# Routing of padding rows in the expert output scatter: spare rows in `y_rows`, no bounds check, destinations computed one tile earlier

A Trainium2 kernel in raw Bass, reviewed for correctness before it was run.

## The reference

~~~python
import numpy as np
import jax
import jax.numpy as jnp
def _softmax(x, axis=-1):
    return jax.nn.softmax(x, axis=axis)
def _gelu(x):
    return jax.nn.gelu(x, approximate=True)
def _silu(x):
    return jax.nn.silu(x)
def _sigmoid(x):
    return jax.nn.sigmoid(x)
def _layernorm(x, axis=-1, eps=1e-05):
    m = jnp.mean(x, axis=axis, keepdims=True)
    v = jnp.var(x, axis=axis, keepdims=True)
    return (x - m) / jnp.sqrt(v + eps)
def _scatter_add(tgt, idx, src, axis=0):
    return tgt.at[idx].add(src)
def _segment_sum(src, seg, n):
    return jax.ops.segment_sum(src, seg, n)
kernel_name = 'mk_seq_preln_d1_jaxref_r4_ac9fea'
def setup_inputs(seed: int=0):
    np.random.seed(seed)
    _w = jnp.asarray
    def _L0_attn_setup():
        import jax, jax.numpy as jnp
        import numpy as np
        MODEL_DIM = 256
        NUM_HEADS = 16
        HEAD_DIM = MODEL_DIM // NUM_HEADS
        WINDOW_SIZE = 64
        BATCH = 1
        SEQ_LEN = 1024
        def local_causal_bias(seq_len, window_size, dtype):
            i = jnp.arange(seq_len)[:, None]
            j = jnp.arange(seq_len)[None, :]
            allowed = (j <= i) & (j > i - window_size)
            neg_inf = jnp.array(-jnp.inf, dtype=dtype)
            return jnp.where(allowed, jnp.array(0.0, dtype=dtype), neg_inf)
        key = jax.random.key(seed)
        k_h, k_q, k_k, k_v, k_o = jax.random.split(key, 5)
        s = 1.0 / np.sqrt(MODEL_DIM)
        hidden = jax.random.normal(k_h, (BATCH, SEQ_LEN, MODEL_DIM), dtype=jnp.float32)
        Wq = jax.random.normal(k_q, (MODEL_DIM, MODEL_DIM), dtype=jnp.float32) * s
        Wk = jax.random.normal(k_k, (MODEL_DIM, MODEL_DIM), dtype=jnp.float32) * s
        Wv = jax.random.normal(k_v, (MODEL_DIM, MODEL_DIM), dtype=jnp.float32) * s
        Wo = jax.random.normal(k_o, (MODEL_DIM, MODEL_DIM), dtype=jnp.float32) * s
        return {'hidden': hidden, 'Wq': Wq, 'Wk': Wk, 'Wv': Wv, 'Wo': Wo}
    _L0_attn_in = _L0_attn_setup()
    def _L0_ffn_setup():
        import jax, jax.numpy as jnp
        import numpy as np
        H = 256
        I = 128
        E = 8
        K = 2
        SI = I * 2
        B, S = (2, 256)
        def _mlp(x, gw, uw, dw):
            return jax.nn.silu(x @ gw.T) * (x @ uw.T) @ dw.T
        key = jax.random.key(seed)
        ks = jax.random.split(key, 9)
        s = 0.02
        return {'x': jax.random.normal(ks[0], (B, S, H), jnp.float32), 'gate_w': jax.random.normal(ks[1], (E, H), jnp.float32) * s, 'lb_bias': jnp.zeros((E,), jnp.float32), 'expert_gate_w': jax.random.normal(ks[2], (E, I, H), jnp.float32) * s, 'expert_up_w': jax.random.normal(ks[3], (E, I, H), jnp.float32) * s, 'expert_down_w': jax.random.normal(ks[4], (E, H, I), jnp.float32) * s, 'shared_gate_w': jax.random.normal(ks[5], (SI, H), jnp.float32) * s, 'shared_up_w': jax.random.normal(ks[6], (SI, H), jnp.float32) * s, 'shared_down_w': jax.random.normal(ks[7], (H, SI), jnp.float32) * s}
    _L0_ffn_in = _L0_ffn_setup()
    _d = {'L0_attn_hidden': _L0_attn_in['hidden'], 'L0_attn_Wq': _L0_attn_in['Wq'], 'L0_attn_Wk': _L0_attn_in['Wk'], 'L0_attn_Wv': _L0_attn_in['Wv'], 'L0_attn_Wo': _L0_attn_in['Wo'], 'L0_ffn_gate_w': _L0_ffn_in['gate_w'], 'L0_ffn_lb_bias': _L0_ffn_in['lb_bias'], 'L0_ffn_expert_gate_w': _L0_ffn_in['expert_gate_w'], 'L0_ffn_expert_up_w': _L0_ffn_in['expert_up_w'], 'L0_ffn_expert_down_w': _L0_ffn_in['expert_down_w'], 'L0_ffn_shared_gate_w': _L0_ffn_in['shared_gate_w'], 'L0_ffn_shared_up_w': _L0_ffn_in['shared_up_w'], 'L0_ffn_shared_down_w': _L0_ffn_in['shared_down_w']}
    _x0 = _d['L0_attn_hidden']
    _d['L0_attn_hidden'] = jax.random.normal(jax.random.fold_in(jax.random.key(seed), 1), (4, 1024, 256), dtype=_x0.dtype)
    del _x0
    return _d
def reference(L0_attn_hidden, L0_attn_Wq, L0_attn_Wk, L0_attn_Wv, L0_attn_Wo, L0_ffn_gate_w, L0_ffn_lb_bias, L0_ffn_expert_gate_w, L0_ffn_expert_up_w, L0_ffn_expert_down_w, L0_ffn_shared_gate_w, L0_ffn_shared_up_w, L0_ffn_shared_down_w):
    def _L0_attn_ref(hidden, Wq, Wk, Wv, Wo):
        import jax, jax.numpy as jnp
        import numpy as np
        MODEL_DIM = 256
        NUM_HEADS = 16
        HEAD_DIM = MODEL_DIM // NUM_HEADS
        WINDOW_SIZE = 64
        BATCH = 1
        SEQ_LEN = 1024
        def local_causal_bias(seq_len, window_size, dtype):
            i = jnp.arange(seq_len)[:, None]
            j = jnp.arange(seq_len)[None, :]
            allowed = (j <= i) & (j > i - window_size)
            neg_inf = jnp.array(-jnp.inf, dtype=dtype)
            return jnp.where(allowed, jnp.array(0.0, dtype=dtype), neg_inf)
        B, S, D = hidden.shape
        def proj(x, W):
            y = jnp.einsum('bsd,ed->bse', x, W)
            return y.reshape(B, S, NUM_HEADS, HEAD_DIM).transpose(0, 2, 1, 3)
        q = proj(hidden, Wq)
        k = proj(hidden, Wk)
        v = proj(hidden, Wv)
        scale = 1.0 / np.sqrt(HEAD_DIM)
        bias = local_causal_bias(S, WINDOW_SIZE, hidden.dtype)
        scores = jnp.einsum('bhqd,bhkd->bhqk', q, k) * scale + bias
        attn = jax.nn.softmax(scores, axis=-1)
        out = jnp.einsum('bhqk,bhkd->bhqd', attn, v)
        out = out.transpose(0, 2, 1, 3).reshape(B, S, D)
        return jnp.einsum('bsd,ed->bse', out, Wo)
    def _L0_ffn_ref(x, gate_w, lb_bias, expert_gate_w, expert_up_w, expert_down_w, shared_gate_w, shared_up_w, shared_down_w):
        import jax, jax.numpy as jnp
        import numpy as np
        H = 256
        I = 128
        E = 8
        K = 2
        SI = I * 2
        B, S = (2, 256)
        def _mlp(x, gw, uw, dw):
            return jax.nn.silu(x @ gw.T) * (x @ uw.T) @ dw.T
        b, s, h = x.shape
        xf = x.reshape(-1, h)
        logits = xf @ gate_w.T + lb_bias
        scores = jax.nn.sigmoid(logits.astype(jnp.float32))
        topw, topi = jax.lax.top_k(scores, K)
        topw = (topw / (topw.sum(-1, keepdims=True) + 1e-08)).astype(x.dtype)
        out = jnp.zeros_like(xf)
        for e in range(E):
            m = topi == e
            sel = m.any(axis=-1)
            cnt = m.sum()
            wmean = (topw * m).sum() / jnp.maximum(cnt, 1).astype(topw.dtype)
            y = _mlp(xf, expert_gate_w[e], expert_up_w[e], expert_down_w[e])
            out = out + jnp.where(sel[:, None], y * wmean, jnp.zeros((), x.dtype))
        out = out.reshape(b, s, h)
        out = out + _mlp(x, shared_gate_w, shared_up_w, shared_down_w)
        return out
    x = L0_attn_hidden
    x = x + _L0_attn_ref(_layernorm(x, axis=-1), L0_attn_Wq, L0_attn_Wk, L0_attn_Wv, L0_attn_Wo)
    x = x + _L0_ffn_ref(_layernorm(x, axis=-1), L0_ffn_gate_w, L0_ffn_lb_bias, L0_ffn_expert_gate_w, L0_ffn_expert_up_w, L0_ffn_expert_down_w, L0_ffn_shared_gate_w, L0_ffn_shared_up_w, L0_ffn_shared_down_w)
    return x
_drawn_inputs = setup_inputs
def setup_inputs(seed=0):
    import zlib
    import numpy as np
    out = dict(_drawn_inputs(seed))
    spreads = {'L0_ffn_lb_bias': (0.0, 0.8)}
    factors = {'L0_ffn_gate_w': 8.0,
     'L0_ffn_expert_gate_w': 6.958,
     'L0_ffn_expert_up_w': 6.864,
     'L0_ffn_expert_down_w': 6.879,
     'L0_ffn_shared_gate_w': 3.461,
     'L0_ffn_shared_up_w': 3.425,
     'L0_ffn_shared_down_w': 3.429}
    for name, (base, spread) in spreads.items():
        noise = np.random.default_rng([zlib.crc32(name.encode()), seed]).standard_normal(out[name].shape)
        drawn = base * np.exp(spread * noise) if base else spread * noise
        out[name] = jnp.asarray(drawn.astype(out[name].dtype))
    for name, factor in factors.items():
        out[name] = (out[name] * factor).astype(out[name].dtype)
    return out
~~~

## The kernel before

This version passed the check below.

Parts that the change does not touch are left out, as marked.

~~~python
from contextlib import ExitStack
import concourse.bass as bass
from concourse import mybir
F32 = mybir.dt.float32
F32R = mybir.dt.float32r
I32 = mybir.dt.int32
BF16 = mybir.dt.bfloat16
ALU = mybir.AluOpType
ACT = mybir.ActivationFunctionType
AX = mybir.AxisListType
P = 128
D = 256
KT = D // P
H, HD = 16, 16
WIN = 64
GT = 256
TPG = GT // P
BPG = GT // WIN
HPT = P // HD
QH = HPT // 2
E = 8
EI = 128
MASKED = -1.0e30
EPS = 1e-5
K = 2
ZR = D + 16
# ... lines 27 to 37 left out
def layer(nc, x, wqkvo, wgate, bias, wffn, identity, consts, out):
    T = x.shape[0]
    NT = T // P
    NG = T // GT
    GPB = 1024 // GT
    XC = 8
    NS = wffn.shape[1] - E
    NTS = expert_tiles(T)
    REGION = T + P
    GA = 5
    NU = 3
    NW = E + NS
    at, NCONST = constants(T)
    with ExitStack() as ctx:
        def sb(name, shape, dt=F32):
            return ctx.enter_context(nc.sbuf_tensor(name, shape, dt))
        def sem(name):
            return ctx.enter_context(nc.semaphore(name))
        def f(ap):
            return ap.bitcast(F32)
        xs = sb("xs", [P, NT, D])
# ... lines 59 to 107 left out
        slot = sb("slot", [P, GPB, K, TPG], I32)
        fill = sb("fill", [P, ZR])
        fill_at = sb("fill_at", [P, E], I32)
        counts = sb("counts", [P, 4, E])
        tile_e, tile_w = sb("tile_e", [P, NTS]), sb("tile_w", [P, NTS])
        NPK = expert_packs(T)
        tile_digits, tile_packs = sb("tile_digits", [P, 8 * NPK]), sb("tile_packs", [P, NPK], I32)
        tile_sums = sb("tile_sums", [P, NPK])
        tile_row = sb("tile_row", [P, NTS + 1], I32)
        dest = sb("dest", [P, 8], I32)
        wD = sb("wD", [P, NS, 2 * P])
# ... lines 119 to 123 left out
        ps = ctx.enter_context(nc.psum_tensor("ps", [P, 8, 512], F32))
        S = [ps[:, 2 * i:2 * i + 2, :] for i in range(2)]
        yo = vm[:, :, :, :, :].rearrange("p a t h d -> p (a t h d)").rearrange("p (b c) -> p b c", b=8)
        vtflat = vt[:, :, :, :, :].rearrange("p a t h d -> p (a t h d)")
        hf = vtflat[:, 0:NU * GT].rearrange("p (a c) -> p a c", a=NU)
# ... lines 129 to 134 left out
        NY = len(ya)
        zin = z[:, :, :, :].rearrange("p g t c -> p (g t) c")
        fit, fit_tiles = probs[:, 0, 0:E], probs[:, 0, E:2 * E]
        e_col, start_col, off_col, row_col, w_col = (probs[:, 0, 16 + i:17 + i] for i in range(5))
        diag = [probs[:, 0, 64 + NTS * i:64 + NTS * (i + 1)] for i in range(3)]
        esc = probs[:, 0, 640:640 + NT * E].rearrange("p (t e) -> p t e", e=E)
        token_sum = probs[:, 0, 896:896 + NT]
        wsum = probs[:, 1, 640:640 + E]
        few = probs[:, 1, 704:704 + E * NT].rearrange("p (e k) -> p e k", e=E)
        def const(name):
            return cst[:, at[name][0]:at[name][0] + at[name][1]]
        s_zt = [sem(f"zT_loaded_{i}") for i in range(5)]
# ... lines 147 to 151 left out
        PV, RT, BANK_A, BANK_B = 4, 5, 6, 7
# ... lines 153 to 156 left out
        LAST = BPG * NG - 1
# ... lines 158 to 197 left out
        s_pl = sem("places_step")
        s_rk, s_cum, s_sl, s_ix, s_sc = (sem("ranking_step"), sem("places_in_psum"), sem("places_copied"),
                                         sem("slots_ready"), [sem(f"rows_scattered_{i}") for i in range(GPB)])
        s_dg, s_tb, s_dw, s_wb = (sem("table_columns"), sem("table_in_psum"), sem("weight_column"), sem("tile_weights_in_psum"))
        s_lgT, s_lgc = sem("logits_by_experts_in_psum"), sem("logits_by_experts_copied")
        s_bc = sem("bias_by_experts")
        s_wD = sem("shared_down_weights_loaded")
        s_cnt, s_fo, s_fill, s_tab, s_tw = (sem("counts_in_psum"), sem("fill_places"), sem("tiles_filled"),
                                            sem("tile_table"), sem("tile_weights"))
        s_zin, s_ysc = [sem(f"rows_loaded_{i}") for i in range(8)], [sem(f"rows_out_{i}") for i in range(8)]
        s_T, s_zh, s_zl = sem("rows_transposed"), sem("rows_hi"), sem("rows_lo")
        s_g1, s_s1, s_h1 = sem("tile_gate_up"), sem("tile_silu"), sem("tile_hidden")
        s_hT, s_hTh, s_hTl = sem("hidden_transposed"), sem("hiddenT_hi"), sem("hiddenT_lo")
        s_d1, s_y1, s_ds = sem("tile_out"), sem("tile_scaled"), sem("tile_places")
        s_ya = [sem(f"expert_rows_{i}") for i in range(NY)]
        s_yy, s_cb = sem("expert_rows_together"), sem("expert_rows_added")
        s_wG = sem("router_weights_split")
        s_esc = sem("router_scores")
        s_rt, s_cs, s_tot = sem("routing_step"), sem("column_sums"), sem("totals_in_psum")
        s_wFh, s_wFl = sem("expert_weights_hi"), sem("expert_weights_lo")
        s_gu, s_sg = sem("gate_up_in_psum"), sem("silu_ready")
        s_hf = sem("hidden_ready")
        s_yd, s_acc, s_out = sem("ffn_out_in_psum"), sem("rows_accumulated"), sem("out_stored")
        z_slots = nc.dram_tensor("z_slots", (E * REGION + P, ZR), F32, kind="Internal").ap()
        y_rows = nc.dram_tensor("y_rows", (K * T, D), F32, kind="Internal").ap()
        zT_dram = nc.dram_tensor("zT_scratch", (NG, P, 2 * KT * GT), F32, kind="Internal").ap()
        def wait_apart(eng, s, value):
            if not isinstance(value, int):
                value = eng.to_reg(value)
                eng.wait_ge(s_w, 16)
            eng.wait_ge(s, value)
        def after(eng, s, value):
            if not isinstance(value, int) or value > 0:
                eng.wait_ge(s, value)
        def weights_at(w):
            return (w + E) % NW
        def sweep(eng, step, prologue, epilogue):
            prologue()
            for g in range(NG):
                step(g, g // GPB, g % GPB, g % 2, min(g, 3), min(NG - 1 - g, 2))
            epilogue()
        def sweep_tiles(eng, tile, begin=None):
            def eight(q):
                if begin:
                    begin(q)
                for m in range(min(8, NTS - 8 * q)):
                    tile(q, m)
            for q in range(-(-NTS // 8)):
                eight(q)
        def later(q, m, d):
            return 8 * q + m + d, q + (m + d) // 8, (m + d) % 8
        XPC = NT // XC
        with nc.Block() as block:
            @block.sync
            def _(eng):
# ... lines 253 to 311 left out
                fill_regs = [eng.alloc_register(f"fill_{e}") for e in range(E)]
                eng.load(fill_regs, fill_at[0:1, :])
                for e in range(E):
                    row = eng.snap(fill_regs[e], min_val=0, max_val=E * REGION - P)
                    eng.dma_start(z_slots[bass.ds(row, P), :], fill[:, :]).then_inc(s_fill, 16)
                eng.dma_start(z_slots[E * REGION:E * REGION + P, :], fill[:, :]).then_inc(s_fill, 16)
                eng.wait_ge(s_fill, 16 * (E + 1))
                eng.wait_ge(s_tab, 1)
                row_regs = [eng.alloc_register(f"row_{m}") for m in range(8)]
                def load_rows_of(q):
                    eng.load(row_regs, tile_row[0:1, bass.ds(8 * q, 8)])
                load_rows_of(0)
                for c in range(GPB):
                    eng.wait_ge(s_sc[c], 64 * NG // GPB)
                def rows_of(q):
                    if q:
                        load_rows_of(q)
                def load_rows(q8, m8):
                    t, q, m = later(q8, m8, 0)
                    row = eng.snap(row_regs[m8], min_val=0, max_val=E * REGION)
                    after(eng, s_T, t - 7)
                    after(eng, s_ds, t - 7)
                    eng.dma_start(zin[:, m, :], z_slots[bass.ds(row, P), :]).then_inc(s_zin[m], 16)
                sweep_tiles(eng, load_rows, rows_of)
                yv = y_rows.rearrange("(t p j) d -> p t (j d)", p=P, j=K)
                ov = out.rearrange("(t p) d -> p t d", p=P)
                def load_experts_rows(g):
                    eng.dma_start(ya[g % NY].rearrange("p j t d -> p t j d").rearrange("p t j d -> p t (j d)"),
                                  yv[:, TPG * g:TPG * (g + 1), :]).then_inc(s_ya[g % NY], 16)
                for m in range(8):
                    eng.wait_ge(s_ysc[m], 16 * len(range(m, NTS, 8)))
                for g in range(NY):
                    load_experts_rows(g)
                for g in range(NG):
                    eng.wait_ge(s_cb, g + 1)
                    if g >= NG - 2:
                        eng.wait_ge(s_acc, g + 1)
                    if g + NY < NG:
                        load_experts_rows(g + NY)
                    eng.dma_start(ov[:, TPG * g:TPG * (g + 1), :], xs[:, TPG * g:TPG * (g + 1), :]).then_inc(s_out, 16)
                eng.wait_ge(s_out, 16 * NG)
            @block.gpsimd
            def _(eng):
                count = [0]
                def chain(ins):
                    count[0] += 1
                    ins.then_inc(s_pool, 1)
                    eng.wait_ge(s_pool, count[0])
                chain(eng.memset(mhalf[:, :], -0.5))
                chain(eng.memset(epsb[:, :], EPS))
                chain(eng.memset(minus1[:, :], -1.0))
                def rstd_of(which, value):
                    eng.wait_ge(s_st[which], TPG * value)
                    if which == 0:
                        after(eng, s_yz[0], TPG * (value - 1))
                        eng.tensor_tensor(minus_mean[:, 0, :], mv[:, 0, :, 0], minus1[:, :], ALU.mult).then_inc(s_mm, 1)
                    eng.tensor_tensor(rstd[:, which, :], mv[:, which, :, 1], epsb[:, :], ALU.add).then_inc(s_ve[which], 1)
                    eng.wait_ge(s_ve[which], value)
                    eng.tensor_tensor(rstd[:, which, :], rstd[:, which, :], mhalf[:, :], ALU.pow).then_inc(s_rs[which], 1)
                    if which == 0:
                        eng.wait_ge(s_rs[0], value)
                        eng.wait_ge(s_mm, value)
                        eng.tensor_tensor(minus_mean[:, 1, :], minus_mean[:, 0, :], rstd[:, 0, :], ALU.mult).then_inc(s_sh, 1)
                chain(eng.memset(neglo[:, :, :], 0.0))
                eng.memset(shift[:, :, :], 0.0).then_inc(s_pad, 1)
                eng.memset(rmax[:, :, :], 0.0).then_inc(s_pad, 1)
                chain(eng.memset(maskf[:, :], 0.0))
                for lo in (0, 64):
                    for c, q, base in ((0, 1, -1), (64, -1, 0)):
                        sl = maskf[lo:lo + 64, c:c + 64]
                        chain(eng.affine_select(out=sl, in_=sl, compare_op=ALU.is_ge, fill=MASKED, base=base,
                                                pattern=[[q, WIN]], channel_multiplier=-q))
                chain(eng.tensor_copy(window_mask[:, :], maskf[:, :]))
                chain(eng.memset(maskf[:, 0:64], MASKED))
                chain(eng.tensor_copy(mask_first[:, :], maskf[:, :]))
                rstd_of(0, 1)
                eng.wait_ge(s_id, 16)
                eng.tensor_copy(identb[:, :], identf[:, :]).then_inc(s_masks, 1)
                eng.memset(onesb[:, :], 1.0).then_inc(s_masks, 1)
                chain(eng.memset(onesf[:, :], 1.0))
                rstd_of(0, 2)
                eng.wait_ge(s_const, 48)
                chain(eng.tensor_copy(before[:, :], const("before")))
                chain(eng.memset(fill[:, 0:D], 0.0))
                chain(eng.memset(fill[:, D:D + 1], 1.0 * K * T))
                chain(eng.memset(fill[:, D + 1:D + 2], -1.0))
                chain(eng.memset(fill[:, D + 2:ZR], 0.0))
                chain(eng.memset(z[:, :, :, D + 2:ZR].rearrange("p g t c -> p (g t) c"), 0.0))
                eng.memset(seen[:, :], 0.0).then_inc(s_setup, 1)
                eng.wait_ge(s_setup, 1)
                def places(G, c):
                    eng.wait_ge(s_rk, 7 * (G + 1))
                    eng.tensor_tensor(picked[:, K, :, :], chosen[:, G % 2, 0, :, :],
                                      const("expert").unsqueeze(1).to_broadcast([P, TPG, E]), ALU.mult).then_inc(s_pl, 1)
                    eng.wait_ge(s_sl, G + 1)
                    eng.tensor_tensor(picked[:, 0:K, :, :], slots[:, :, :].unsqueeze(1).to_broadcast([P, K, TPG, E]),
                                      chosen[:, G % 2, :, :, :], ALU.mult).then_inc(s_pl, 1)
                    eng.tensor_tensor(seen[:, :], seen[:, :], sel[:, TPG * G, :], ALU.add).then_inc(s_pl, 1)
                    eng.wait_ge(s_pl, 8 * G + 3)
                    eng.tensor_tensor(seen[:, :], seen[:, :], sel[:, TPG * G + 1, :], ALU.add).then_inc(s_pl, 1)
                    for n, w in ((5, 4), (6, 2), (7, 1)):
                        eng.tensor_tensor(picked[:, :, :, 0:w], picked[:, :, :, 0:w], picked[:, :, :, w:2 * w],
                                          ALU.add).then_inc(s_pl, 1)
                        eng.wait_ge(s_pl, 8 * G + n)
                    eng.tensor_copy(slot[:, c, :, :], picked[:, 0:K, :, 0]).then_inc(s_ix, 1)
                    eng.tensor_copy(z[:, c, :, D + 1], picked[:, K, :, 0]).then_inc(s_pl, 1)
                def scatter(G, c, pairs=range(TPG * K)):
                    if 0 in pairs:
                        eng.wait_ge(s_pl, 8 * (G + 1))
                        eng.wait_ge(s_ix, G + 1)
                    for n in pairs:
                        t, j = n // K, n % K
                        eng.indirect_dma_start(z_slots, bass.IndirectOffsetOnAxis(ap=slot[:, c, j, t:t + 1], axis=0),
                                               z[:, c, t, :], None, bounds_check=E * REGION - 1,
                                               oob_is_err=False).then_inc(s_sc[c], 16)
                def step(g, turn, place, par, old, ahead):
                    if g and g + 2 < NG:
# ... lines 429 to 435 left out
                                eng.wait_ge(s_nm, BPG * (g + 1) + 1)
                            scatter(g - GPB, place, (n,))
                    if not ahead:
                        places(g - 3, (place + 1) % GPB)
                        scatter(g - 3, (place + 1) % GPB, (0, 1))
                    if old:
                        if g > GPB:
                            eng.wait_ge(s_sc[(g - 1) % GPB], 64 * ((g - 1) // GPB))
                        rstd_of(1, g)
                def prologue():
                    rstd_of(0, 3)
                def epilogue():
                    scatter(NG - 4, 0, (2, 3))
                    places(NG - 3, 1)
                    eng.wait_ge(s_sc[(NG - 1) % GPB], 64 * ((NG - 1) // GPB))
                    rstd_of(1, NG)
                    scatter(NG - 3, 1)
                    places(NG - 2, 2)
                    scatter(NG - 2, 2)
                    places(NG - 1, 3)
                    scatter(NG - 1, 3)
                sweep(eng, step, prologue, epilogue)
                def rows_out(q8, m8):
                    t, q, m = later(q8, m8, 0)
                    wait_apart(eng, s_y1, t + 1)
                    wait_apart(eng, s_ds, t + 1)
                    eng.indirect_dma_start(y_rows, bass.IndirectOffsetOnAxis(ap=dest[:, m:m + 1], axis=0),
                                           yo[:, m, :], None, bounds_check=K * T - 1, oob_is_err=False
                                           ).then_inc(s_ysc[m], 16)
                sweep_tiles(eng, rows_out)
                for g in range(NG):
                    rows = ya[g % NY]
                    eng.wait_ge(s_ya[g % NY], 16 * (g // NY + 1))
                    eng.tensor_tensor(rows[:, 0, :, :], rows[:, 0, :, :], rows[:, 1, :, :], ALU.add).then_inc(s_yy, 1)
            @block.tensor
            def _(eng):
                def product(out, lhsT, rhs, start, stop, skip=False):
                    for n, (a, b) in enumerate(((0, 0), (0, 1), (1, 0))):
                        mm = eng.matmul(out, lhsT(a), rhs(b), start=start and n == 0,
                                        stop=stop and n == 2, skip_group_check=skip)
                    return mm
                def bank(n):
                    return ps[:, n, :].rearrange("p (a c) -> p a c", a=2)
                def transposes(src, out_bank, s_done):
                    for k in range(KT):
                        for t in range(TPG):
                            mm = eng.transpose(bank(out_bank)[:, k, t * P:(t + 1) * P],
                                               src[:, t, k * P:(k + 1) * P], identf[:, :])
                    mm.then_inc(s_done, 1)
                def yT_of(G):
                    eng.wait_ge(s_yz[0], TPG * (G + 1))
                    transposes(y, BANK_A, s_yTp)
# ... lines 488 to 515 left out
                def scores_of(b, par, n, mask):
                    rows = [slice(64 * c, 64 * c + 64) for c in range(2)]
                    for c in range(2):
                        eng.matmul(S[n % 2][:, c, :].rearrange("p (h q) -> p h q", q=WIN), mask[rows[c], :],
                                   identb[rows[c], 64 * c:64 * c + 64].unsqueeze(1).to_broadcast([64, HPT, WIN]),
                                   start=True, stop=False)
                    for m in range(KT):
                        for c in range(2):
                            mm = eng.matmul(S[n % 2][:, c, m * QH * WIN:(m + 1) * QH * WIN],
                                            kT[rows[c], par, m, n:n + 2, :].rearrange("p a c -> p (a c)"),
                                            bd[rows[c], par, m, n, :, :].rearrange("p h q -> p (h q)"),
                                            start=False, stop=m == KT - 1)
                    mm.then_inc(s_S, 1)
                def maxima_T(b, n):
                    eng.wait_ge(s_R, b + 1)
                    if n is not None:
                        eng.wait_ge(s_nm, b)
                    eng.transpose(ps[:, RT, 0:P], rmax[:, (n or 0) % 2, :], identf[:, :]).then_inc(s_RT, 1)
                def shift_of(b, g, n):
                    eng.wait_ge(s_mr[n % 2], 32 * (2 * g + n // 2 + 1))
                    for c in range(2):
                        mm = eng.matmul(S[n % 2][:, c, :], onesb[64 * c:64 * c + 64, :], shiftb[64 * c:64 * c + 64, n % 2, :, 1],
                                        start=False, stop=True, skip_group_check=True)
                    mm.then_inc(s_M, 1)
                def pv_of(b, par, n, wait):
# ... lines 541 to 596 left out
                def places_of(G):
# ... lines 598 to 600 left out
                    out = [ps[:, RT, 256 + E * t:256 + E * (t + 1)] for t in range(TPG)]
                    eng.matmul(out[0], before[:, :], one[0], start=True, stop=False)
                    eng.matmul(out[0], onesb[:, :], seen[:, :], start=False, stop=True)
                    eng.matmul(out[1], before[:, :], one[1], start=True, stop=False)
                    eng.matmul(out[1], onesb[:, :], one[0], start=False, stop=False)
                    eng.matmul(out[1], onesb[:, :], seen[:, :], start=False, stop=True).then_inc(s_cum, 1)
                def step(g, turn, place, par, old, ahead):
                    for n in range(BPG):
# ... lines 609 to 709 left out
                def epilogue():
# ... lines 711 to 759 left out
                    eng.wait_ge(s_dw, 1)
                    eng.matmul(ps[:, BANK_B, 256:256 + NTS], onesf[:, :], diag[2], start=True, stop=True).then_inc(s_wb, 1)
                    down(6)
                    gate_up(9)
# ... lines 764 to 813 left out
                sweep_tiles(eng, tile)
                eng.wait_ge(s_h1, NTS)
                gate_up(NS * GA)
                tile_down(*later(0, NTS - 1, 0))
                eng.wait_ge(s_y1, NTS)
                gate_up(NS * GA + 1)
                for i in range(NS * GA, NS * NG):
# ... lines 821 to 824 left out
            def _(eng):
                def flat(ap):
                    return ap.rearrange("p a k c -> p (a k c)")
                def hi_of(dst, src_bank, s_in, s_out, G):
# ... lines 829 to 995 left out
                def scaled(t, q, m):
                    eng.wait_ge(s_d1, t + 1)
                    after(eng, s_ysc[m], 16 * q)
                    w = tile_w[:, t:t + 1] if isinstance(t, int) else tile_w[:, bass.ds(t, 1)]
                    eng.activation(yo[:, m, :], ps[:, 2 + m % 2, 0:D], ACT.Copy, scale=w).then_inc(s_y1, 1)
                def tile(q, m):
                    if 8 * q + m + 2 < NTS:
# ... lines 1003 to 1015 left out
            def _(eng):
# ... lines 1017 to 1062 left out
                def residual(G):
                    eng.wait_ge(s_wo, TPG * (G + 1))
                    for t in range(TPG):
                        xt = xs[:, TPG * G + t, :]
                        eng.tensor_tensor(xt, xt, ps[:, BANK_B, t * D:(t + 1) * D], ALU.add).then_inc(s_x2, 1)
                    eng.wait_ge(s_x2, TPG * (G + 1))
                def residual_of_last(t):
                    eng.wait_ge(s_wo, TPG * (NG - 1) + t + 1)
                    xt = xs[:, NT - TPG + t, :]
                    eng.tensor_tensor(xt, xt, ps[:, wo_banks[t], t * D:(t + 1) * D], ALU.add).then_inc(s_x2, 1)
                    eng.wait_ge(s_x2, TPG * (NG - 1) + t + 1)
                def split_weights(w, half):
# ... lines 1075 to 1078 left out
                def logits_add(G):
                    eng.wait_ge(s_lgp, G + 1)
                    by_tokens = ps[:, BANK_B, GT:GT + TPG * P].rearrange("p (t c) -> p t c", t=TPG)
                    eng.tensor_reduce(logits[:, bass.ds(TPG * G, TPG), :], by_tokens[:, :, 0:2 * E].rearrange("p t (a e) -> p t e a", a=2),
                                      AX.X, ALU.add).then_inc(s_lg, 1)
                def link(ins, value):
                    ins.then_inc(s_rk, 1)
# ... lines 1086 to 1106 left out
                def places_copy(G):
                    eng.wait_ge(s_cum, G + 1)
                    after(eng, s_ix, G)
                    eng.tensor_tensor(slots[:, :, :], ps[:, RT, 256:256 + TPG * E].rearrange("p (t e) -> p t e", e=E),
                                      const("region").unsqueeze(1).to_broadcast([P, TPG, E]), ALU.add).then_inc(s_sl, 1)
                def last_blocks(g, n):
                    b = BPG * g + n
# ... lines 1114 to 1171 left out
                def prologue():
# ... lines 1173 to 1191 left out
                    for h in range(2, QH):
                        eng.tensor_scalar(bd[:, 0, :, :, h, :], qs[:, :].rearrange("p (m n q) -> p m n q", m=KT, n=BPG),
                                          const("quad")[:, h:h + 1], None, ALU.mult).then_inc(s_bd2, 1)
                    normalise(0, 1)
                    eng.wait_ge(s_pad, 2)
# ... lines 1197 to 1204 left out
                    eng.wait_ge(s_bc, 2)
                    eng.tensor_reduce(bias_col[:, :], rank[:, 0, :], AX.X, ALU.add).then_inc(s_bc, 1)
                    eng.memset(f(wG[:, 1, :, 1, :]), 0.0).then_inc(s_wG, 1)
                    eng.tensor_copy(wG[:, 0, :, 0, :], graw[:, :, :]).then_inc(s_wG, 1)
# ... lines 1209 to 1216 left out
                def accumulate(g):
# ... lines 1218 to 1220 left out
                    xg = xs[:, TPG * g:TPG * (g + 1), :].rearrange("p t d -> p (t d)")
                    eng.tensor_tensor(xg, xg, ps[:, 2 + (g + GA) % 2, :], ALU.add).then_inc(s_acc, 1)
                count = [0]
                def chain(ins):
# ... lines 1225 to 1228 left out
                def count_tiles():
                    eng.wait_ge(s_cnt, 1)
                    eng.wait_ge(s_pv, BPG * NG)
                    chain(eng.tensor_copy(tokens, ps[:, RT, 288:288 + E]))
                    eng.tensor_tensor(fill_at[:, :], tokens, const("region"), ALU.add).then_inc(s_fo, 1)
                    chain(eng.tensor_tensor(few, tokens.unsqueeze(2).to_broadcast([P, E, NT]),
                                           const("tile_rows").unsqueeze(1).to_broadcast([P, E, NT]), ALU.is_gt))
                    chain(eng.tensor_reduce(tiles, few, AX.X, ALU.add))
                    chain(eng.tensor_tensor(few[:, :, 0:E], tiles.unsqueeze(1).to_broadcast([P, E, E]),
                                           const("upto").rearrange("p (e f) -> p e f", e=E), ALU.mult))
                    chain(eng.tensor_reduce(tiles_end, few[:, :, 0:E], AX.X, ALU.add))
                def tile_table():
                    chain(eng.tensor_scalar(fit, tiles_end, const("index"), None, ALU.is_le))
                    chain(eng.tensor_reduce(e_col, fit, AX.X, ALU.add))
                    chain(eng.tensor_tensor(fit_tiles, fit, tiles, ALU.mult))
                    chain(eng.tensor_reduce(start_col, fit_tiles, AX.X, ALU.add))
                    chain(eng.tensor_scalar(off_col, start_col, const("index"), -1.0 * P, ALU.subtract, ALU.mult))
                    chain(eng.tensor_scalar(row_col, e_col, 1.0 * REGION, off_col, ALU.mult, ALU.add))
                    eng.tensor_scalar(diag[0], identf[:, 0:NTS], e_col, None, ALU.mult)
                    eng.tensor_scalar(diag[1], identf[:, 0:NTS], row_col, None, ALU.mult).then_inc(s_dg, 1)
                def tile_places():
                    eng.memset(tile_row[:, NTS:NTS + 1], 0)
                    chain(eng.memset(tile_digits[:, :], 0.0))
                    eng.wait_ge(s_tb, 1)
                    chain(eng.tensor_scalar(tile_row[:, 0:NTS], ps[:, BANK_B, 64 + NTS:64 + 2 * NTS], 1.0 * E * REGION, None, ALU.min))
                    chain(eng.tensor_scalar(tile_digits[:, 0:NTS], ps[:, BANK_B, 64:64 + NTS], 1.0 * (E - 1), None, ALU.min))
                    chain(eng.tensor_tensor(tile_digits[:, :], tile_digits[:, :], const("octal"), ALU.mult))
                    chain(eng.tensor_reduce(tile_sums[:, :], tile_digits[:, :].rearrange("p (n j) -> p n j", j=8), AX.X, ALU.add))
                    chain(eng.tensor_copy(tile_packs[:, :], tile_sums[:, :]))
                    chain(eng.tensor_copy(tile_e[:, :], ps[:, BANK_B, 64:64 + NTS]))
                    eng.memset(h1[:, 0, 0, 0:1], 0.0).then_inc(s_tab, 1)
                def token_weights():
                    eng.wait_ge(s_esc, 1)
                    chain(eng.tensor_tensor(esc, esc, sel[:, :, :], ALU.mult))
                    chain(eng.tensor_reduce(token_sum, esc, AX.X, ALU.add))
                def weight_sums():
                    chain(eng.tensor_scalar(token_sum, token_sum, 1e-8, None, ALU.add))
                    chain(eng.reciprocal(token_sum, token_sum))
                    chain(eng.tensor_tensor(esc, esc, token_sum.unsqueeze(2).to_broadcast([P, NT, E]), ALU.mult))
                    eng.tensor_reduce(wsum, esc.rearrange("p t e -> p e t"), AX.X, ALU.add).then_inc(s_cs, 1)
                def mean_weights():
                    eng.wait_ge(s_tot, 1)
                    chain(eng.tensor_scalar(mean_w, tokens, 1.0, None, ALU.max))
                    chain(eng.reciprocal(mean_w, mean_w))
                    chain(eng.tensor_tensor(mean_w, mean_w, ps[:, BANK_B, 0:E], ALU.mult))
                def weight_column():
                    chain(eng.tensor_scalar(fit, const("expert"), e_col, None, ALU.is_equal))
                    chain(eng.tensor_tensor(fit, fit, mean_w, ALU.mult))
                    chain(eng.tensor_reduce(w_col, fit, AX.X, ALU.add))
                    eng.tensor_scalar(diag[2], identf[:, 0:NTS], w_col, None, ALU.mult).then_inc(s_dw, 1)
                def tile_weights():
                    eng.wait_ge(s_wb, 1)
                    eng.tensor_copy(tile_w[:, :], ps[:, BANK_B, 256:256 + NTS]).then_inc(s_tw, 1)
                def epilogue():
                    def zT_lo(G):
# ... lines 1284 to 1288 left out
                    residual_of_last(0)
                    statistics(1, NG - 1, (0,), False)
                    places_copy(NG - 3)
                    normalise(1, NG - 2, GPB - 2)
# ... lines 1293 to 1327 left out
                sweep(eng, step, prologue, epilogue)
                def rows_lo(t, q, m):
                    eng.wait_ge(s_zh, t + 1)
                    eng.tensor_tensor(z1[:, m % 2, 1, :], ps[:, 4 + m % 2, 0:D], f(z1[:, m % 2, 0, :]),
                                      ALU.subtract).then_inc(s_zl, 1)
                def hidden(t, q, m):
                    eng.wait_ge(s_s1, t + 1)
                    after(eng, s_hT, t - 1)
                    eng.tensor_tensor(h1[:, m % 2, 1, :], h1[:, m % 2, 0, :], ps[:, m % 2, P:2 * P], ALU.mult).then_inc(s_h1, 1)
                def hidden_lo(t, q, m):
                    eng.wait_ge(s_hTh, t + 1)
                    eng.tensor_tensor(hT[:, m % 2, 1, :], ps[:, 6 + m % 2, 0:P], f(hT[:, m % 2, 0, :]),
                                      ALU.subtract).then_inc(s_hTl, 1)
                def destinations(t, q, m):
                    eng.wait_ge(s_zin[m], 16 * (q + 1))
                    after(eng, s_ysc[m], 16 * q)
                    eng.tensor_scalar(dest[:, m:m + 1], zin[:, m, D + 1:D + 2], tile_e[:, t:t + 1], zin[:, m, D:D + 1],
                                      ALU.not_equal, ALU.add).then_inc(s_ds, 1)
                def tile(q, m):
                    if 8 * q + m + 2 < NTS:
                        rows_lo(*later(q, m, 2))
                    if 8 * q + m + 1 < NTS:
                        hidden(*later(q, m, 1))
                    hidden_lo(*later(q, m, 0))
                    destinations(*later(q, m, 0))
                rows_lo(0, 0, 0)
                rows_lo(1, 0, 1)
                accumulate(GA - 1)
                hidden(0, 0, 0)
                sweep_tiles(eng, tile)
                def combined(g):
                    eng.wait_ge(s_yy, g + 1)
                    if g < NG - 2:
                        eng.wait_ge(s_acc, max(g, GA - 1) + 1)
                    eng.tensor_tensor(xs[:, TPG * g:TPG * (g + 1), :], xs[:, TPG * g:TPG * (g + 1), :],
                                      ya[g % NY][:, 0, :, :], ALU.add).then_inc(s_cb, 1)
                turn_of = [max(5 * g // 4 + 3, 2 * (g - GA) + 3) for g in range(NG - 2)] + [NS * (NG - GA) - 1] * 2
                for n in range(NS * (NG - GA)):
                    hidden_of(NS * GA + n)
                    if n % 2 and 1 < n < NS * (NG - GA) - 1:
                        accumulate(GA + (n - 3) // 2)
                    for g in range(NG):
                        if turn_of[g] == n:
                            combined(g)
                accumulate(NG - 2)
                accumulate(NG - 1)
def kernel(**inputs):
    import numpy as np
    import concourse.bacc as bacc
    from concourse import mybir as my
    from concourse.bass_utils import run_bass_kernel_spmd
    def transposed(w):
        return w.T.reshape(KT, P, w.shape[0]).transpose(1, 0, 2)
    a = {k: np.asarray(v) for k, v in inputs.items()}
    x = a["L0_attn_hidden"]
    heads = np.arange(H).reshape(2, KT, QH).transpose(1, 0, 2).reshape(-1)
    by_heads = (HD * heads[:, None] + np.arange(HD)).reshape(-1)
    wqkvo = np.stack([transposed(a["L0_attn_Wq"][by_heads]), transposed(a["L0_attn_Wk"][by_heads]),
                      transposed(a["L0_attn_Wv"]), transposed(a["L0_attn_Wo"])], 1)
# ... lines 1387 to 1393 left out
    T = x.shape[0] * x.shape[1]
    e, p = np.arange(E), np.arange(P)
    values = {
        "token": K * (p[:, None] + P * np.arange(T // P)),
        "before": p[:, None] < p,
        "region": e * (T + P),
        "expert": e,
        "lower": (e[:, None] > e).reshape(-1),
        "upto": (e[:, None] >= e).reshape(-1),
        "tile_rows": P * np.arange(T // P),
        "tile": np.arange(expert_tiles(T)),
        "choice": np.arange(K),
        "quad": p[:, None] // HD % QH == np.arange(QH),
        "index": p[:, None],
        "octal": 8 ** (np.arange(8 * expert_packs(T)) % 8),
    }
# ... lines 1410 to 1422 left out
    arrays = {k: np.ascontiguousarray(v) for k, v in arrays.items()}
    nc = bacc.Bacc("TRN2", target_bir_lowering=False, num_devices=1)
    args = [nc.dram_tensor(k, v.shape, my.dt.from_np(v.dtype), kind="ExternalInput").ap() for k, v in arrays.items()]
    args.append(nc.dram_tensor("out", arrays["x"].shape, my.dt.float32, kind="ExternalOutput").ap())
# ... lines 1427 to 1430 left out
~~~

## The change

Padding rows of an expert tile used to get an out-of-range index that the bounds check of the scatter dropped. They now get a real place: `y_rows` grows by P rows, and the fill block carries `K * T - 1 + p`, so each padding row of a tile lands in its own spare row. The scatter then needs no bounds check. The vector engine computes `destinations` one tile ahead, so that the wait on `s_y1` also covers `dest` and GpSimd issues one wait fewer per tile.

~~~diff
--- before.py
+++ after.py
@@ -218,9 +218,9 @@
         s_gu, s_sg = sem("gate_up_in_psum"), sem("silu_ready")
         s_hf = sem("hidden_ready")
         s_yd, s_acc, s_out = sem("ffn_out_in_psum"), sem("rows_accumulated"), sem("out_stored")
         z_slots = nc.dram_tensor("z_slots", (E * REGION + P, ZR), F32, kind="Internal").ap()
-        y_rows = nc.dram_tensor("y_rows", (K * T, D), F32, kind="Internal").ap()
+        y_rows = nc.dram_tensor("y_rows", (K * T + P, D), F32, kind="Internal").ap()
         zT_dram = nc.dram_tensor("zT_scratch", (NG, P, 2 * KT * GT), F32, kind="Internal").ap()
         def wait_apart(eng, s, value):
             if not isinstance(value, int):
                 value = eng.to_reg(value)
@@ -332,9 +332,9 @@
                     after(eng, s_T, t - 7)
                     after(eng, s_ds, t - 7)
                     eng.dma_start(zin[:, m, :], z_slots[bass.ds(row, P), :]).then_inc(s_zin[m], 16)
                 sweep_tiles(eng, load_rows, rows_of)
-                yv = y_rows.rearrange("(t p j) d -> p t (j d)", p=P, j=K)
+                yv = y_rows[0:K * T, :].rearrange("(t p j) d -> p t (j d)", p=P, j=K)
                 ov = out.rearrange("(t p) d -> p t d", p=P)
                 def load_experts_rows(g):
                     eng.dma_start(ya[g % NY].rearrange("p j t d -> p t j d").rearrange("p t j d -> p t (j d)"),
                                   yv[:, TPG * g:TPG * (g + 1), :]).then_inc(s_ya[g % NY], 16)
@@ -392,9 +392,9 @@
                 rstd_of(0, 2)
                 eng.wait_ge(s_const, 48)
                 chain(eng.tensor_copy(before[:, :], const("before")))
                 chain(eng.memset(fill[:, 0:D], 0.0))
-                chain(eng.memset(fill[:, D:D + 1], 1.0 * K * T))
+                chain(eng.tensor_scalar(fill[:, D:D + 1], const("index"), 1.0 * (K * T - 1), None, ALU.add))
                 chain(eng.memset(fill[:, D + 1:D + 2], -1.0))
                 chain(eng.memset(fill[:, D + 2:ZR], 0.0))
                 chain(eng.memset(z[:, :, :, D + 2:ZR].rearrange("p g t c -> p (g t) c"), 0.0))
                 eng.memset(seen[:, :], 0.0).then_inc(s_setup, 1)
@@ -456,12 +456,11 @@
                     scatter(NG - 1, 3)
                 sweep(eng, step, prologue, epilogue)
                 def rows_out(q8, m8):
                     t, q, m = later(q8, m8, 0)
-                    wait_apart(eng, s_y1, t + 1)
-                    wait_apart(eng, s_ds, t + 1)
+                    eng.wait_ge(s_y1, t + 1)
                     eng.indirect_dma_start(y_rows, bass.IndirectOffsetOnAxis(ap=dest[:, m:m + 1], axis=0),
-                                           yo[:, m, :], None, bounds_check=K * T - 1, oob_is_err=False
+                                           yo[:, m, :], None
                                            ).then_inc(s_ysc[m], 16)
                 sweep_tiles(eng, rows_out)
                 for g in range(NG):
                     rows = ya[g % NY]
@@ -1348,13 +1347,15 @@
                         rows_lo(*later(q, m, 2))
                     if 8 * q + m + 1 < NTS:
                         hidden(*later(q, m, 1))
                     hidden_lo(*later(q, m, 0))
-                    destinations(*later(q, m, 0))
+                    if 8 * q + m + 1 < NTS:
+                        destinations(*later(q, m, 1))
                 rows_lo(0, 0, 0)
                 rows_lo(1, 0, 1)
                 accumulate(GA - 1)
                 hidden(0, 0, 0)
+                destinations(0, 0, 0)
                 sweep_tiles(eng, tile)
                 def combined(g):
                     eng.wait_ge(s_yy, g + 1)
                     if g < NG - 2:
~~~

## The check

The check is the build for the chip, then a run in the instruction-level simulator with its race detector on. The run must end, and the outputs must be finite and agree with the reference within bounds. The ways it can end:

A. it passes
B. a data race: two accesses to the same memory (SBUF, PSUM or DRAM) that nothing orders, a PSUM bank conflict among them
C. a semaphore race: a wait that different increments can meet, or an increment or clear that is not ordered with a wait and can change what the wait sees
D. deadlock or hang: instructions wait on each other for ever, whether the build finds the cycle, the simulator stops, or the run times out
E. NaN or inf turns up in an output or on the way
F. wrong values: finite, but they differ from the reference by more than the check allows
G. a read of memory that was never written or still holds another tile's data, or an access out of bounds
H. the build refuses the kernel: no space, an operand or instruction that the hardware rules do not allow, or a check of the builder such as low-precision accumulation
I. the chip stops the program with an error

## The review, before the run

**Index values.** `fill[:, D:D + 1]` becomes `p + K*T - 1`, and `fill[:, D + 1]` stays -1. `destinations` adds `(-1 != tile_e)`, which is always 1 because `tile_e` is at least 0. With T = 4096 the padding places are 8192 + p, at most 8319, and `y_rows` has 8320 rows. Real rows give 2*token + 0 or 1, at most 8191. All these values are exact in fp32. Dropping `bounds_check` is therefore in range.

**Rows without a valid index.** The last tile of an expert reaches at most P - 1 rows past its count, and the fill block covers P rows there. Unused tiles are clamped to `E * REGION`, where the extra fill block lies. No row is unwritten.

**Fill write.** The GpSimd `tensor_scalar` follows `eng.wait_ge(s_const, 48)`, which already guards `const("before")`, and it is chained. `const("index")` is one column, matching the output. The operation is plain fp32 add.

**Removed wait on `s_ds`.** `rows_out(t)` waits `s_y1 >= t + 1`. `scaled(t)` waits `s_d1 >= t + 1`, and the down product needs the low half written by `hidden_lo(t)`. On the vector engine `destinations(t)` is now issued in trip t - 1, ahead of `hidden_lo(t)`. The later increment covers the earlier instruction, as the code already assumes for `diag[0]` and `diag[1]` with `s_dg`. The wait of the down product is in omitted lines, but it must exist for `hT`.

**Counts and reuse.**
- `destinations(0, 0, 0)` plus one call per trip with `t + 1 < NTS` gives NTS increments of `s_ds`, in order.
- `load_rows(t)` waits `s_ds >= t - 7`, so `zin` slot t - 8 has been read.
- `dest[:, m]` is rewritten only after `s_ysc[m] >= 16 * q`.

**Deadlock.** In trip t, `destinations(t+1)` waits for scatter t - 7. That needs `hidden_lo(t - 7)`, issued seven trips earlier. Its rows are needed earlier still by the lookahead of `rows_lo`. No cycle was found.

**Reader.** `yv` is limited to `y_rows[0:K * T, :]`, so spare rows are never read and the pairing of j is unchanged. Padding inputs are zero, so spare rows receive zeros. Numerics are unaffected.

**Least trusted place: the spare rows across scatters.** Within one DMA the 128 indices are distinct. Across DMAs they repeat: every tile with padding writes from row 8192 upward. Before the change these rows were dropped, so any two scatters touched disjoint rows.

What orders scatter t against scatter t + 1? `rows_out` waits only on `s_y1`. The completion semaphore `s_ysc[m]` is waited on by `scaled` and `destinations` eight tiles later, and by the sync engine at the end. Tiles at distance 8 or more are ordered, while distances 1 to 7 are not.

The tile table makes such pairs arise. `tile_row` has NTS + 1 columns and is loaded eight at a time, which fits NTS = 71. The 8192 routed rows need at least 64 tiles, and about 68 with eight partial ones. The remaining tiles at the end are wholly padding and adjacent, so each writes all of rows 8192 to 8319. An expert with fewer than eight tiles can also put two partial tiles close together.

The Trainium skill's page "DMA: Bandwidth & Descriptors" says that sharing a queue or engine does not order two DMAs, and that only the completion semaphore does. These are write-after-write pairs in DRAM that nothing orders. The data is harmless, but a detector that resolves indirect rows should report it.

The remaining doubt is whether the detector resolves indirect rows. The earlier version kept several scatters to `z_slots` in flight with no waits between them, and that passed. Exact rows explain this, but so would leaving out indirect targets or treating one queue as ordered. No line in the code closes the question.

Chances: A 0.39, B 0.50, C 0.02, D 0.02, E 0.01, F 0.02, G 0.02, H 0.02, I 0.00.

Forecast: B

## The result

The version failed with a data race.

~~~text
RaceCondition: Single-core race (core 0)
WRITE(y_rows) without proper synchronization with prior op WRITE(y_rows) that updates rows_out_3 to 32, but this WRITE only waited on rows_out_3 >= 16. Both are SDMA packets (numbered per (queue, engine) ring, over the whole run, in the order their producers registered them): prior is packet #75 on SWDGE queue 0 (qPoolDynamic) engine 2; current is packet #82 on SWDGE queue 0 (qPoolDynamic) engine 10: different SDMA engines of one queue, and nothing but a waited semaphore orders packets across engines. Remedy: wait the earlier DMA's semaphore before issuing the later one, or keep every packet o [cut]
Prior Instruction I-1984 :  PL DMACopy out=[dt.float32@y_rows_set:[[256, 8320], [1, 256]]] in=[dt.float32@vm_set+768:[[2048, 128], [1, 256]], dt.int32@dest_set+3:[[8, 128], [1, 1]], R[Pool_last_index_1982]] queue=qPoolDynamic mode=Copy oob_is_err=True cce_op=AluOpType.bypass single_packet=False ant_dge_precooked=False  update:S[rows_out_3]+=16
Current Instruction I-2012 :  PL DMACopy out=[dt.float32@y_rows_set:[[256, 8320], [1, 256]]] in=[dt.float32@vm_set+512:[[2048, 128], [1, 256]], dt.int32@dest_set+2:[[8, 128], [1, 1]], R[Pool_last_index_2010]] queue=qPoolDynamic mode=Copy oob_is_err=True cce_op=AluOpType.bypass single_packet=False ant_dge_precooked=False  update:S[rows_out_2]+=16
~~~

## The repair

A later version passed the same check. Against the failing version:

~~~diff
--- before.py
+++ after.py
@@ -213,19 +213,19 @@
         s_yy, s_cb = sem("expert_rows_together"), sem("expert_rows_added")
         s_wG = sem("router_weights_split")
         s_esc = sem("router_scores")
         s_rt, s_cs, s_tot = sem("routing_step"), sem("column_sums"), sem("totals_in_psum")
         s_wFh, s_wFl = sem("expert_weights_hi"), sem("expert_weights_lo")
         s_gu, s_sg = sem("gate_up_in_psum"), sem("silu_ready")
         s_hf = sem("hidden_ready")
         s_yd, s_acc, s_out = sem("ffn_out_in_psum"), sem("rows_accumulated"), sem("out_stored")
         z_slots = nc.dram_tensor("z_slots", (E * REGION + P, ZR), F32, kind="Internal").ap()
-        y_rows = nc.dram_tensor("y_rows", (K * T + P, D), F32, kind="Internal").ap()
+        y_rows = nc.dram_tensor("y_rows", (K * T, D), F32, kind="Internal").ap()
         zT_dram = nc.dram_tensor("zT_scratch", (NG, P, 2 * KT * GT), F32, kind="Internal").ap()
         def wait_apart(eng, s, value):
             if not isinstance(value, int):
                 value = eng.to_reg(value)
                 eng.wait_ge(s_w, 16)
             eng.wait_ge(s, value)
         def after(eng, s, value):
             if not isinstance(value, int) or value > 0:
                 eng.wait_ge(s, value)
@@ -327,19 +327,19 @@
                     if q:
                         load_rows_of(q)
                 def load_rows(q8, m8):
                     t, q, m = later(q8, m8, 0)
                     row = eng.snap(row_regs[m8], min_val=0, max_val=E * REGION)
                     after(eng, s_T, t - 7)
                     after(eng, s_ds, t - 7)
                     eng.dma_start(zin[:, m, :], z_slots[bass.ds(row, P), :]).then_inc(s_zin[m], 16)
                 sweep_tiles(eng, load_rows, rows_of)
-                yv = y_rows[0:K * T, :].rearrange("(t p j) d -> p t (j d)", p=P, j=K)
+                yv = y_rows.rearrange("(t p j) d -> p t (j d)", p=P, j=K)
                 ov = out.rearrange("(t p) d -> p t d", p=P)
                 def load_experts_rows(g):
                     eng.dma_start(ya[g % NY].rearrange("p j t d -> p t j d").rearrange("p t j d -> p t (j d)"),
                                   yv[:, TPG * g:TPG * (g + 1), :]).then_inc(s_ya[g % NY], 16)
                 for m in range(8):
                     eng.wait_ge(s_ysc[m], 16 * len(range(m, NTS, 8)))
                 for g in range(NY):
                     load_experts_rows(g)
                 for g in range(NG):
@@ -387,19 +387,19 @@
                 rstd_of(0, 1)
                 eng.wait_ge(s_id, 16)
                 eng.tensor_copy(identb[:, :], identf[:, :]).then_inc(s_masks, 1)
                 eng.memset(onesb[:, :], 1.0).then_inc(s_masks, 1)
                 chain(eng.memset(onesf[:, :], 1.0))
                 rstd_of(0, 2)
                 eng.wait_ge(s_const, 48)
                 chain(eng.tensor_copy(before[:, :], const("before")))
                 chain(eng.memset(fill[:, 0:D], 0.0))
-                chain(eng.tensor_scalar(fill[:, D:D + 1], const("index"), 1.0 * (K * T - 1), None, ALU.add))
+                chain(eng.memset(fill[:, D:D + 1], 1.0 * K * T))
                 chain(eng.memset(fill[:, D + 1:D + 2], -1.0))
                 chain(eng.memset(fill[:, D + 2:ZR], 0.0))
                 chain(eng.memset(z[:, :, :, D + 2:ZR].rearrange("p g t c -> p (g t) c"), 0.0))
                 eng.memset(seen[:, :], 0.0).then_inc(s_setup, 1)
                 eng.wait_ge(s_setup, 1)
                 def places(G, c):
                     eng.wait_ge(s_rk, 7 * (G + 1))
                     eng.tensor_tensor(picked[:, K, :, :], chosen[:, G % 2, 0, :, :],
                                       const("expert").unsqueeze(1).to_broadcast([P, TPG, E]), ALU.mult).then_inc(s_pl, 1)
@@ -449,23 +449,25 @@
                     places(NG - 3, 1)
                     eng.wait_ge(s_sc[(NG - 1) % GPB], 64 * ((NG - 1) // GPB))
                     rstd_of(1, NG)
                     scatter(NG - 3, 1)
                     places(NG - 2, 2)
                     scatter(NG - 2, 2)
                     places(NG - 1, 3)
                     scatter(NG - 1, 3)
                 sweep(eng, step, prologue, epilogue)
+                y_limit = eng.alloc_register("y_limit")
+                eng.reg_mov(y_limit, K * T - 1)
                 def rows_out(q8, m8):
                     t, q, m = later(q8, m8, 0)
                     eng.wait_ge(s_y1, t + 1)
                     eng.indirect_dma_start(y_rows, bass.IndirectOffsetOnAxis(ap=dest[:, m:m + 1], axis=0),
-                                           yo[:, m, :], None
+                                           yo[:, m, :], None, bounds_check=y_limit, oob_is_err=False
                                            ).then_inc(s_ysc[m], 16)
                 sweep_tiles(eng, rows_out)
                 for g in range(NG):
                     rows = ya[g % NY]
                     eng.wait_ge(s_ya[g % NY], 16 * (g // NY + 1))
                     eng.tensor_tensor(rows[:, 0, :, :], rows[:, 0, :, :], rows[:, 1, :, :], ALU.add).then_inc(s_yy, 1)
             @block.tensor
             def _(eng):
                 def product(out, lhsT, rhs, start, stop, skip=False):
~~~

## Which parts matter

Each of these was run through the same check:

- only the part of the repair at lines 336 to 336 (from `yv = y_rows[0:K * T, :].rearrange("(t p j) d -> p t (j d)", p=P, j=K)`) of the failing version: was refused by the build ("ValueError: Cannot solve for t in group ["t", "p", "j"]. input_dims = [["t", "p", "j"], ["d"]], input_shape = [8320, 256], assignments = {"j": 2, "p": 128} /   line 1428, in kernel: layer(nc, *args) /   line 251, in layer: @block.sync")
- only the part of the repair at lines 396 to 396 (from `chain(eng.tensor_scalar(fill[:, D:D + 1], const("index"), 1.0 * (K * T`) of the failing version: failed with a data race, as before
- only the part of the repair at lines 458 to 458 (from `def rows_out(q8, m8):`) of the failing version: failed with a data race, as before
- the repair without its part at lines 222 to 222 (from `y_rows = nc.dram_tensor("y_rows", (K * T + P, D), F32, kind="Internal"`) of the failing version: was refused by the build ("ValueError: Cannot solve for t in group ["t", "p", "j"]. input_dims = [["t", "p", "j"], ["d"]], input_shape = [8320, 256], assignments = {"j": 2, "p": 128} /   line 1430, in kernel: layer(nc, *args) /   line 251, in layer: @block.sync")
- the repair without its part at lines 336 to 336 (from `yv = y_rows[0:K * T, :].rearrange("(t p j) d -> p t (j d)", p=P, j=K)`) of the failing version: passed the check
- the repair without its part at lines 396 to 396 (from `chain(eng.tensor_scalar(fill[:, D:D + 1], const("index"), 1.0 * (K * T`) of the failing version: passed the check

## Why

**The fault.** Three edits route the padding rows, though the runs show that the second is not needed for the race. `y_rows` grows to `(K * T + P, D)`. The fill column becomes `const("index")` plus `1.0 * (K * T - 1)`. The scatter loses `bounds_check=K * T - 1, oob_is_err=False`. A padding row that was dropped before now writes DRAM.

`destinations` adds 1 to the fill value, so the fill row p goes to place 8192 + p. The fill block starts at the expert's count, so the first padding row of any partial tile goes to row 8192. Any two tiles with padding therefore write that row. Their real rows remain disjoint.

**The count behind the message.** The prior DMA uses `dest_set+3` and `vm_set+768`, which is slot m = 3. Scatter t = 3 raises `rows_out_3` to 16 and t = 11 raises it to 32, so the prior DMA is tile 11. The current one uses `dest_set+2`, slot m = 2.

GpSimd waits only `eng.wait_ge(s_y1, t + 1)`. What it learns of earlier scatters comes through `after(eng, s_ysc[m], 16 * q)` in `scaled` and in `destinations`. `scaled(11)` waits `rows_out_3 >= 16`, and only `scaled(19)` waits for 32. The m = 2 tile after 11 and before 19 is t = 18. On the vector engine, `destinations(19)` also waits for 32, but it is issued after `hidden_lo(18)`, so tile 18 does not inherit that wait. Tiles 11 and 18 are seven apart, one short of the slot reuse that would order them.

At least 64 tiles are needed for the 8192 routed rows. Tiles 11 and 18 are therefore in use, and each can hold padding only as the last tile of an expert. Which partition carries row 8192 depends on each expert's count, which fits the two different SDMA engines named, 2 and 10.

**The repair.** The cure is `bounds_check=y_limit, oob_is_err=False` on the scatter. Padding indices exceed `K * T - 1` and are dropped again, so no two scatters share a row. This removes the shared writes rather than hiding them; the waits stay as they were.

The parts that were run sort the rest:

- The repair without line 396 passed. The fill value does not matter once its rows are dropped. Line 396 alone still raced, because all padding then goes to one row, 8193.
- The repair without line 336 passed. A slice of the whole tensor is the same view.
- Line 336 alone, and the repair without line 222, were refused by the build. 8320 rows do not split into groups of 256, so these runs say nothing about the race.
- Line 458 alone raced. By its line number, that part is the insertion in front of `def rows_out`, which sets up `y_limit`. The `bounds_check` argument is at line 462, so the register had no user in that run.

Removing the `s_ds` wait and moving `destinations` one tile ahead are not the cause: the repaired version keeps both, and by the code the old wait on `s_ds` also reached back only to scatters eight or more tiles earlier. The register in place of an immediate is not the cure either; the earlier version passed with the immediate.

**Not settled.** No run shows line 462 without line 222. Keeping the 8320 rows and the slice and restoring only the bounds check should also pass by the arithmetic (not run). The message prints the whole tensor, not the row, so row 8192 is derived from the code. That the detector resolves indirect rows is inferred: versions with no wait between nearby scatters pass when padding is dropped, and the pair reported is seven tiles apart rather than adjacent.

## On a chip

Probably only the checker objects: the writes really are unordered, since the Trainium skill's page "DMA: Bandwidth & Descriptors" says nothing orders DMAs across engines except a waited completion semaphore. By the code, padding inputs are zero, so both writers store zeros, and `yv = y_rows[0:K * T, :]` never reads the spare rows. No run on a chip is shown.

## The review in hindsight

The review forecast B and named the right place, "the spare rows across scatters". The deciding step was asking which rows two different scatters share after the drop was removed: "Across DMAs they repeat: every tile with padding writes from row 8192 upward." It then found the limit of the existing order, "Tiles at distance 8 or more are ordered, while distances 1 to 7 are not." The reported pair, counted out as tiles 11 and 18, is at distance 7.

It offered two sources of such pairs. The reported one is its second, an expert with fewer than eight tiles, rather than the wholly padded tiles at the end.

Its clearance of the removed `s_ds` wait and of the shifted `destinations` also held, because the passing repair keeps both. The 0.39 left on A rested on whether the detector resolves indirect rows, which the code could not settle; the doubt was stated openly.

## What to carry to other kernels

When a bounds check that dropped padding writes is replaced by a spare region, the dropped writes become real ones. Check that the spare rows are distinct across every DMA that can be in flight together, not only within one DMA. Count how far apart two scatters must be before a completion semaphore orders them; with the eight slots here, the waits on slot reuse leave distances 1 to 7 unordered. That the data is zero and never read did not satisfy the race detector.
